# Semaphore layout for the chunked image load that feeds the patch-embedding matmuls in a two-block ViT tower kernel

A Trainium2 kernel in raw Bass, reviewed for correctness before it was run.

## The reference

~~~python
import numpy as np
import jax
import jax.numpy as jnp
def _softmax(x, axis=-1):
    return jax.nn.softmax(x, axis=axis)
def _gelu(x):
    return jax.nn.gelu(x, approximate=True)
def _silu(x):
    return jax.nn.silu(x)
def _sigmoid(x):
    return jax.nn.sigmoid(x)
def _layernorm(x, axis=-1, eps=1e-05):
    m = jnp.mean(x, axis=axis, keepdims=True)
    v = jnp.var(x, axis=axis, keepdims=True)
    return (x - m) / jnp.sqrt(v + eps)
def _scatter_add(tgt, idx, src, axis=0):
    return tgt.at[idx].add(src)
def _segment_sum(src, seg, n):
    return jax.ops.segment_sum(src, seg, n)
kernel_name = 'mk_vit_tower_d2_tok_img256_r4_5aeefe'
def setup_inputs(seed: int=0):
    np.random.seed(seed)
    _w = jnp.asarray
    def _rec_inputs():
        import jax
        import jax.numpy as jnp
        _rk = jax.random.key(seed)
        x = -0.0003702 + 0.999946 * jax.random.normal(jax.random.fold_in(_rk, 1), (128, 1, 84, 84), jnp.float32)
        return x
    x = _rec_inputs()
    def _L0_tok_setup():
        import jax, jax.numpy as jnp
        import numpy as np
        PH, PW = (64, 25)
        SH, SW = (64, 12)
        def _unfold(x, ph, pw, sh, sw):
            B, C, H, W = x.shape
            nh = (H - ph) // sh + 1
            nw = (W - pw) // sw + 1
            rows = jnp.arange(nh)[:, None] * sh + jnp.arange(ph)[None, :]
            cols = jnp.arange(nw)[:, None] * sw + jnp.arange(pw)[None, :]
            p = x[:, :, rows, :]
            p = p[:, :, :, :, cols]
            p = jnp.transpose(p, (0, 2, 4, 1, 3, 5))
            return p.reshape(B, nh * nw, C * ph * pw)
        key = jax.random.key(seed)
        kx, kw = jax.random.split(key, 2)
        x = jax.random.normal(kx, (64, 1, 64, 1000), dtype=jnp.float32)
        in_dim = 1 * PH * PW
        weight = jax.random.normal(kw, (in_dim, 64), dtype=jnp.float32) / np.sqrt(in_dim).astype(np.float32)
        bias = jnp.zeros((64,), dtype=jnp.float32)
        return {'x': x, 'weight': weight, 'bias': bias}
    _L0_tok_all = _L0_tok_setup()
    _L0_tok_in = {k: v for k, v in _L0_tok_all.items() if k in ('weight', 'bias')}
    del _L0_tok_all
    def _L0_attn_setup():
        import jax, jax.numpy as jnp
        import numpy as np
        B, N, D = (8, 512, 64)
        key = jax.random.key(seed)
        k1, k2, k3, k4 = jax.random.split(key, 4)
        s = D ** (-0.5)
        return {'x': jax.random.normal(k1, (B, N, D), dtype=jnp.float32), 'Wq': jax.random.normal(k2, (D, D), dtype=jnp.float32) * s, 'Wk': jax.random.normal(k3, (D, D), dtype=jnp.float32) * s, 'Wv': jax.random.normal(k4, (D, D), dtype=jnp.float32) * s}
    _L0_attn_all = _L0_attn_setup()
    _L0_attn_in = {k: v for k, v in _L0_attn_all.items() if k in ('Wq', 'Wk', 'Wv')}
    del _L0_attn_all
    def _L0_ffn_setup():
        import jax, jax.numpy as jnp
        import numpy as np
        B, S, H, NH, NE = (4, 256, 64, 4, 4)
        D = H // NH
        EPS = 1e-08
        def layernorm(x, g, b):
            m = jnp.mean(x, axis=-1, keepdims=True)
            v = jnp.mean((x - m) ** 2, axis=-1, keepdims=True)
            return (x - m) / jnp.sqrt(v + EPS) * g + b
        key = jax.random.key(seed)
        ks = jax.random.split(key, 18)
        sc = 0.05
        return {'x': jax.random.normal(ks[0], (B, S, H), jnp.float32), 'hl_w': jax.random.normal(ks[1], (NH, D, H), jnp.float32) * sc, 'hl_b': jax.random.normal(ks[2], (NH, D), jnp.float32) * sc, 'wq': jax.random.normal(ks[3], (NH, NE, D, D), jnp.float32) * sc, 'wk': jax.random.normal(ks[4], (NH, D, D), jnp.float32) * sc, 'wv': jax.random.normal(ks[5], (NH, D, D), jnp.float32) * sc, 'gate_w': jax.random.normal(ks[6], (NH, NE, NE * D), jnp.float32) * sc, 'gate_b': jax.random.normal(ks[7], (NH, NE), jnp.float32) * sc, 'ln_g': jnp.ones((D,), jnp.float32), 'ln_b': jnp.zeros((D,), jnp.float32), 'fc1_w': jax.random.normal(ks[8], (D, D), jnp.float32) * sc, 'fc1_b': jax.random.normal(ks[9], (D,), jnp.float32) * sc, 'fc2_w': jax.random.normal(ks[10], (D, D), jnp.float32) * sc, 'fc2_b': jax.random.normal(ks[11], (D,), jnp.float32) * sc, 'fnorm_g': jnp.ones((D,), jnp.float32), 'fnorm_b': jnp.zeros((D,), jnp.float32), 'fgate_w': jax.random.normal(ks[12], (NH, H), jnp.float32) * sc}
    _L0_ffn_all = _L0_ffn_setup()
    _L0_ffn_in = {k: v for k, v in _L0_ffn_all.items() if k in ('hl_w', 'hl_b', 'wq', 'wk', 'wv', 'gate_w', 'gate_b', 'ln_g', 'ln_b', 'fc1_w', 'fc1_b', 'fc2_w', 'fc2_b', 'fnorm_g', 'fnorm_b', 'fgate_w')}
    del _L0_ffn_all
    def _L1_attn_setup():
        import jax, jax.numpy as jnp
        import numpy as np
        EMBED_DIM = 64
        B, S = (4, 2048)
        key = jax.random.key(seed)
        ks = jax.random.split(key, 9)
        d = EMBED_DIM
        s = 1.0 / np.sqrt(d)
        return {'x': jax.random.normal(ks[0], (B, S, d), dtype=jnp.float32), 'Wq': jax.random.uniform(ks[1], (d, d), jnp.float32, -s, s), 'bq': jax.random.uniform(ks[2], (d,), jnp.float32, -s, s), 'Wk': jax.random.uniform(ks[3], (d, d), jnp.float32, -s, s), 'bk': jax.random.uniform(ks[4], (d,), jnp.float32, -s, s), 'Wv': jax.random.uniform(ks[5], (d, d), jnp.float32, -s, s), 'bv': jax.random.uniform(ks[6], (d,), jnp.float32, -s, s), 'Wo': jax.random.uniform(ks[7], (d, d), jnp.float32, -s, s), 'bo': jax.random.uniform(ks[8], (d,), jnp.float32, -s, s)}
    _L1_attn_all = _L1_attn_setup()
    _L1_attn_in = {k: v for k, v in _L1_attn_all.items() if k in ('Wq', 'bq', 'Wk', 'bk', 'Wv', 'bv', 'Wo', 'bo')}
    del _L1_attn_all
    def _L1_ffn_setup():
        import jax, jax.numpy as jnp
        import numpy as np
        C = 64
        HID = 256
        E = 8
        TEMP = 1.0
        key = jax.random.key(seed)
        ks = jax.random.split(key, 7)
        x = jax.random.normal(ks[0], (8, 4096, C), dtype=jnp.float32)
        W1 = jax.random.normal(ks[1], (C, HID), dtype=jnp.float32) * 0.02
        b1 = jnp.zeros((HID,), dtype=jnp.float32)
        Wg = jax.random.normal(ks[2], (HID, E), dtype=jnp.float32) * 0.02
        bg = jnp.zeros((E,), dtype=jnp.float32)
        Wd = jax.random.normal(ks[3], (E, HID, C), dtype=jnp.float32) * 0.02
        bd = jnp.zeros((E, C), dtype=jnp.float32)
        return {'x': x, 'W1': W1, 'b1': b1, 'Wg': Wg, 'bg': bg, 'Wd': Wd, 'bd': bd}
    _L1_ffn_all = _L1_ffn_setup()
    _L1_ffn_in = {k: v for k, v in _L1_ffn_all.items() if k in ('W1', 'b1', 'Wg', 'bg', 'Wd', 'bd')}
    del _L1_ffn_all
    return {'x': x, 'L0_tok_weight': _L0_tok_in['weight'], 'L0_tok_bias': _L0_tok_in['bias'], 'L0_attn_Wq': _L0_attn_in['Wq'], 'L0_attn_Wk': _L0_attn_in['Wk'], 'L0_attn_Wv': _L0_attn_in['Wv'], 'L0_ffn_hl_w': _L0_ffn_in['hl_w'], 'L0_ffn_hl_b': _L0_ffn_in['hl_b'], 'L0_ffn_wq': _L0_ffn_in['wq'], 'L0_ffn_wk': _L0_ffn_in['wk'], 'L0_ffn_wv': _L0_ffn_in['wv'], 'L0_ffn_gate_w': _L0_ffn_in['gate_w'], 'L0_ffn_gate_b': _L0_ffn_in['gate_b'], 'L0_ffn_ln_g': _L0_ffn_in['ln_g'], 'L0_ffn_ln_b': _L0_ffn_in['ln_b'], 'L0_ffn_fc1_w': _L0_ffn_in['fc1_w'], 'L0_ffn_fc1_b': _L0_ffn_in['fc1_b'], 'L0_ffn_fc2_w': _L0_ffn_in['fc2_w'], 'L0_ffn_fc2_b': _L0_ffn_in['fc2_b'], 'L0_ffn_fnorm_g': _L0_ffn_in['fnorm_g'], 'L0_ffn_fnorm_b': _L0_ffn_in['fnorm_b'], 'L0_ffn_fgate_w': _L0_ffn_in['fgate_w'], 'L1_attn_Wq': _L1_attn_in['Wq'], 'L1_attn_bq': _L1_attn_in['bq'], 'L1_attn_Wk': _L1_attn_in['Wk'], 'L1_attn_bk': _L1_attn_in['bk'], 'L1_attn_Wv': _L1_attn_in['Wv'], 'L1_attn_bv': _L1_attn_in['bv'], 'L1_attn_Wo': _L1_attn_in['Wo'], 'L1_attn_bo': _L1_attn_in['bo'], 'L1_ffn_W1': _L1_ffn_in['W1'], 'L1_ffn_b1': _L1_ffn_in['b1'], 'L1_ffn_Wg': _L1_ffn_in['Wg'], 'L1_ffn_bg': _L1_ffn_in['bg'], 'L1_ffn_Wd': _L1_ffn_in['Wd'], 'L1_ffn_bd': _L1_ffn_in['bd']}
def reference(x, L0_tok_weight, L0_tok_bias, L0_attn_Wq, L0_attn_Wk, L0_attn_Wv, L0_ffn_hl_w, L0_ffn_hl_b, L0_ffn_wq, L0_ffn_wk, L0_ffn_wv, L0_ffn_gate_w, L0_ffn_gate_b, L0_ffn_ln_g, L0_ffn_ln_b, L0_ffn_fc1_w, L0_ffn_fc1_b, L0_ffn_fc2_w, L0_ffn_fc2_b, L0_ffn_fnorm_g, L0_ffn_fnorm_b, L0_ffn_fgate_w, L1_attn_Wq, L1_attn_bq, L1_attn_Wk, L1_attn_bk, L1_attn_Wv, L1_attn_bv, L1_attn_Wo, L1_attn_bo, L1_ffn_W1, L1_ffn_b1, L1_ffn_Wg, L1_ffn_bg, L1_ffn_Wd, L1_ffn_bd):
    import jax
    import jax.numpy as jnp
    def _L0_tok_ref(x, weight, bias):
        import jax, jax.numpy as jnp
        import numpy as np
        PH, PW = (64, 25)
        SH, SW = (64, 12)
        def _unfold(x, ph, pw, sh, sw):
            B, C, H, W = x.shape
            nh = (H - ph) // sh + 1
            nw = (W - pw) // sw + 1
            rows = jnp.arange(nh)[:, None] * sh + jnp.arange(ph)[None, :]
            cols = jnp.arange(nw)[:, None] * sw + jnp.arange(pw)[None, :]
            p = x[:, :, rows, :]
            p = p[:, :, :, :, cols]
            p = jnp.transpose(p, (0, 2, 4, 1, 3, 5))
            return p.reshape(B, nh * nw, C * ph * pw)
        p = _unfold(x, PH, PW, SH, SW)
        return jax.nn.gelu(jnp.einsum('bnk,kd->bnd', p, weight) + bias, approximate=False)
    def _L0_attn_ref(x, Wq, Wk, Wv):
        import jax, jax.numpy as jnp
        import numpy as np
        B, N, D = (8, 512, 64)
        q = jnp.einsum('bnd,ed->bne', x, Wq)
        k = jnp.einsum('bnd,ed->bne', x, Wk)
        v = jnp.einsum('bnd,ed->bne', x, Wv)
        energy = jnp.einsum('bqd,bkd->bqk', q, k)
        scaling = jnp.asarray(x.shape[-1] ** (-0.5), x.dtype)
        att = jax.nn.softmax(energy, axis=-1) * scaling
        out = jnp.einsum('bqk,bkv->bqv', att, v)
        return out
    def _L0_ffn_ref(x, hl_w, hl_b, wq, wk, wv, gate_w, gate_b, ln_g, ln_b, fc1_w, fc1_b, fc2_w, fc2_b, fnorm_g, fnorm_b, fgate_w):
        import jax, jax.numpy as jnp
        import numpy as np
        B, S, H, NH, NE = (4, 256, 64, 4, 4)
        D = H // NH
        EPS = 1e-08
        def layernorm(x, g, b):
            m = jnp.mean(x, axis=-1, keepdims=True)
            v = jnp.mean((x - m) ** 2, axis=-1, keepdims=True)
            return (x - m) / jnp.sqrt(v + EPS) * g + b
        b, s, h = x.shape
        nh, d, _ = wk.shape
        ne = wq.shape[1]
        sx = jnp.einsum('bsh,ndh->bnsd', x, hl_w) + hl_b[None, :, None, :]
        pad = sx == 0
        q = jnp.einsum('bnsd,neod->bneso', sx, wq)
        k = jnp.einsum('bnsd,nod->bnso', sx, wk)
        v = jnp.einsum('bnsd,nod->bnso', sx, wv)
        causal = jnp.where(jnp.tril(jnp.ones((s, s), bool)), 0.0, -jnp.inf).astype(x.dtype)
        scores = jnp.einsum('bnesd,bntd->bnest', q, k) * d ** 0.5 + causal
        att = jax.nn.softmax(scores, axis=-1)
        qkv = jnp.einsum('bnest,bntd->bnesd', att, v)
        qkv = jnp.where(pad[:, :, None], 0.0, qkv)
        out = jnp.transpose(qkv, (0, 1, 3, 2, 4)).reshape(b, nh, s, ne * d)
        gs = jax.nn.softmax(jnp.einsum('bnsf,nef->bnse', out, gate_w) + gate_b[None, :, None, :], axis=-1)
        mixed = jnp.einsum('bnsed,bnse->bnsd', out.reshape(b, nh, s, ne, d), gs)
        resid = sx[jnp.arange(nh), jnp.arange(nh)]
        hn = layernorm(mixed + resid, ln_g, ln_b)
        f_n = jnp.transpose(hn, (0, 2, 1, 3)).reshape(b, s, h)
        fx = f_n.reshape(b, s, nh, d)
        pm = fx == 0
        hx = jnp.where(pm, 0.0, fx @ fc1_w.T + fc1_b)
        hx = jax.nn.relu(hx)
        hx = jnp.where(pm, 0.0, hx @ fc2_w.T + fc2_b)
        hx = layernorm(hx + fx, fnorm_g, fnorm_b)
        fout = hx.reshape(b, s, h)
        fg = jax.nn.softmax(fout @ fgate_w.T, axis=-1)
        return (fout.reshape(b, s, nh, d) * fg[..., None]).reshape(b, s, h)
    def _L1_attn_ref(x, Wq, bq, Wk, bk, Wv, bv, Wo, bo):
        import jax, jax.numpy as jnp
        import numpy as np
        EMBED_DIM = 64
        B, S = (4, 2048)
        d = x.shape[-1]
        scaling = d ** (-0.5)
        q = x @ Wq.T + bq
        k = x @ Wk.T + bk
        v = x @ Wv.T + bv
        scores = jnp.einsum('bsd,btd->bst', q, k) * scaling
        weights = jax.nn.softmax(scores, axis=-1)
        attn = jnp.einsum('bst,btd->bsd', weights, v)
        return attn @ Wo.T + bo
    def _L1_ffn_ref(x, W1, b1, Wg, bg, Wd, bd):
        import jax, jax.numpy as jnp
        import numpy as np
        C = 64
        HID = 256
        E = 8
        TEMP = 1.0
        orig_shape = x.shape
        xf = x.reshape(-1, orig_shape[-1])
        H = jax.nn.gelu(xf @ W1 + b1, approximate=False)
        probs = jax.nn.softmax((H @ Wg + bg) / TEMP, axis=-1)
        assign = jnp.argmax(probs, axis=-1)
        out = jnp.zeros_like(xf)
        for e in range(Wd.shape[0]):
            y = H @ Wd[e] + bd[e]
            sel = (assign == e)[:, None]
            out = out + jnp.where(sel, probs[:, e:e + 1] * y, 0.0)
        return out.reshape(orig_shape)
    h = _L0_tok_ref(x, L0_tok_weight, L0_tok_bias)
    h = h + _L0_attn_ref(_layernorm(h, axis=-1), L0_attn_Wq, L0_attn_Wk, L0_attn_Wv)
    h = h + _L0_ffn_ref(_layernorm(h, axis=-1), L0_ffn_hl_w, L0_ffn_hl_b, L0_ffn_wq, L0_ffn_wk, L0_ffn_wv, L0_ffn_gate_w, L0_ffn_gate_b, L0_ffn_ln_g, L0_ffn_ln_b, L0_ffn_fc1_w, L0_ffn_fc1_b, L0_ffn_fc2_w, L0_ffn_fc2_b, L0_ffn_fnorm_g, L0_ffn_fnorm_b, L0_ffn_fgate_w)
    h = h + _L1_attn_ref(_layernorm(h, axis=-1), L1_attn_Wq, L1_attn_bq, L1_attn_Wk, L1_attn_bk, L1_attn_Wv, L1_attn_bv, L1_attn_Wo, L1_attn_bo)
    h = h + _L1_ffn_ref(_layernorm(h, axis=-1), L1_ffn_W1, L1_ffn_b1, L1_ffn_Wg, L1_ffn_bg, L1_ffn_Wd, L1_ffn_bd)
    return h
_drawn_inputs = setup_inputs
def setup_inputs(seed=0):
    import zlib
    import numpy as np
    out = dict(_drawn_inputs(seed))
    spreads = {'L0_tok_bias': (0.0, 0.1),
     'L0_ffn_ln_g': (1.0, 0.2),
     'L0_ffn_ln_b': (0.0, 0.1),
     'L0_ffn_fnorm_g': (1.0, 0.2),
     'L0_ffn_fnorm_b': (0.0, 0.1),
     'L1_ffn_b1': (0.0, 0.61),
     'L1_ffn_bg': (0.0, 0.347),
     'L1_ffn_bd': (0.0, 0.401)}
    factors = {'L0_ffn_wq': 8.0,
     'L0_ffn_wk': 8.0,
     'L0_ffn_gate_w': 32.154,
     'L0_ffn_gate_b': 22.578,
     'L0_ffn_fc1_w': 4.679,
     'L0_ffn_fc1_b': 8.0,
     'L0_ffn_fc2_w': 3.914,
     'L1_attn_bq': 7.997,
     'L1_attn_bk': 64.0,
     'L1_ffn_W1': 3.65,
     'L1_ffn_Wg': 3.935,
     'L1_ffn_Wd': 8.0}
    for name, (base, spread) in spreads.items():
        noise = np.random.default_rng([zlib.crc32(name.encode()), seed]).standard_normal(out[name].shape)
        drawn = base * np.exp(spread * noise) if base else spread * noise
        out[name] = jnp.asarray(drawn.astype(out[name].dtype))
    for name, factor in factors.items():
        out[name] = (out[name] * factor).astype(out[name].dtype)
    return out
~~~

## The kernel before

This version failed with a semaphore race:

~~~text
SemaphoreRace: PE (I-81) waits for semaphore $101 x_in >= 16, which can be met by SP (I-53) (incremented it to 16) and also by SP (I-58) (incremented it to 96): on hardware the wait may pass after either.
~~~

~~~python
import concourse.bass as bass
from concourse import mybir
from contextlib import ExitStack
B, S, D = 128, 5, 64
PH, PW, SW = 64, 25, 12
PAIRS = (SW * (S - 1) + PW + 1) // 2
STEPS = SW // 2
NH, DH, NE = 4, 16, 4
HID, E = 256, 8
KC = HID // 128
EPS, EPS_FFN = 1e-5, 1e-8
S0 = 3
W128 = {}
_at = 0
for _n, _c in (("ident", 128), ("wg", KC * E), ("gate_w", 2 * NE * NH), ("onehot", NH * 128), ("gate_b", NE * NH),
               ("ln_g", D), ("ln_b", D), ("fn_g", D), ("fn_b", D), ("fgate", NH * D), ("bg", E), ("first", E),
               ("bd", S * D)):
    W128[_n] = (_at, _c)
    _at += _c
N128 = _at
W65 = {}
_at = 0
for _n, _c in (("a0_q", D), ("a0_k", D), ("a0_v", D), ("hl_t", D + 1), ("hl", D), ("bd_v", D), ("bd_q", NE * D),
               ("bd_k", D), ("fc1", D), ("fc2", D), ("a1_q", D + 1), ("a1_k", D + 1), ("a1_v", D + 1),
               ("a1_o", D), ("w1", HID), ("bo", D), ("tok_b", S * D), ("ones", 128)):
    W65[_n] = (_at, _c)
    _at += _c
N65 = _at
def vit_tower_kernel(nc: bass.Bass, x: bass.AP, w_tok: bass.AP, w128: bass.AP, w65: bass.AP, wd: bass.AP,
                     out: bass.AP):
    fp32 = mybir.dt.float32
    ALU = mybir.AluOpType
    ACT = mybir.ActivationFunctionType
    X = mybir.AxisListType.X
    ctx = ExitStack()
    with ctx:
        def sb(name, shape):
            return ctx.enter_context(nc.sbuf_tensor(name, shape, fp32))
        def sem(name):
            return ctx.enter_context(nc.semaphore(name))
        x_sb = sb("x_sb", [128, PAIRS, B])
        wt_sb = sb("wt_sb", [128, D + STEPS * 2 * D])
        c128 = sb("c128", [128, N128])
        c65 = sb("c65", [65, N65])
        wd_sb = sb("wd_sb", [128, KC, E * D])
        t0q = sb("t0q", [D, 2 * D])
        t1q = sb("t1q", [D + 1, 2 * D + 1])
        mq = sb("mq", [D, NE * D])
        wf = sb("wf", [D + 1, 2 * D + NE * D])
        h = sb("h", [B, S, D])
        st = sb("st", [B, S, 6])
        ag = sb("ag", [B, S, 2])
        lnv = sb("lnv", [B, S])
        rstd = sb("rstd", [B, S])
        xc = sb("xc", [B, S, D])
        xa = sb("xa", [B, S, D + 1])
        aT = sb("aT", [D + 1, S, B])
        prod = sb("prod", [B, S * S * (D + 1)])
        sc = sb("sc", [B, S, S])
        mx = sb("mx", [B, S])
        p = sb("p", [B, S, S])
        sm = sb("sm", [B, S])
        att = sb("att", [B, S, D])
        sxv = sb("sxv", [B, S, 2 * D])
        fprod = sb("fprod", [B, S * NE * D])
        fs = sb("fs", [B, S, S, NE * NH])
        fm = sb("fm", [B, S, NE * NH])
        fp = sb("fp", [B, S, S, NE * NH])
        fr = sb("fr", [B, S, NE * NH])
        notpad = sb("notpad", [B, S, D])
        om = sb("om", [B, S, NE * D])
        omT = sb("omT", [128, 2 * S, B])
        lg = sb("lg", [B, S, NE * NH])
        gm = sb("gm", [B, S, NH])
        gs = sb("gs", [B, S, NE * NH])
        gr = sb("gr", [B, S, NH])
        y = sb("y", [B, S * NH, DH])
        yc = sb("yc", [B, S * NH, DH])
        sq = sb("sq", [B, S * NH, DH])
        s1 = sb("s1", [B, S * NH])
        s2 = sb("s2", [B, S * NH])
        ls = sb("ls", [B, S * NH])
        rs = sb("rs", [B, S * NH])
        f1 = sb("f1", [B, S, D + 1])
        m1 = sb("m1", [B, S, D])
        m1T = sb("m1T", [D, S, B])
        hT = sb("hT", [D + 1, S, B])
        fo = sb("fo", [B, S, D])
        fg = sb("fg", [B, S, NH])
        fgm = sb("fgm", [B, S])
        fge = sb("fge", [B, S, NH])
        fgr = sb("fgr", [B, S])
        gT = sb("gT", [128, KC, S, B])
        ml = sb("ml", [B, S, E])
        mm_ = sb("mm_", [B, S])
        me = sb("me", [B, S, E])
        mr = sb("mr", [B, S])
        mp = sb("mp", [B, S, E])
        mt = sb("mt", [B, S, E])
        wsel = sb("wsel", [B, S, E])
        wselT = sb("wselT", [S * E, B])
        yprod = sb("yprod", [B, 2, E * D])
        ysum = sb("ysum", [B, S, D])
        fin = sb("fin", [B, S, D])
        c_eps = sb("c_eps", [128, 1])
        c_epsf = sb("c_epsf", [128, 1])
        bank = [ctx.enter_context(nc.psum_tensor(f"bank{i}", [128, 512], fp32)) for i in range(8)]
        def c1(name):
            a, n = W128[name]
            return c128[:, a:a + n]
        def c6(name, rows=65):
            a, n = W65[name]
            return c65[0:rows, a:a + n]
        ident = c1("ident")
        wt_in = sem("wt_in")
        x_in = sem("x_in")
        c128_in = sem("c128_in")
        c65_in = sem("c65_in")
        wd_in = sem("wd_in")
        tok_done = sem("tok_done")
        h_ready = sem("h_ready")
        var_ready = sem("var_ready")
        rstd_ready = sem("rstd_ready")
        xa_ready = sem("xa_ready")
        turned = sem("turned")
        aT_lo = sem("aT_lo")
        aT_hi = sem("aT_hi")
        prep_mm = sem("prep_mm")
        prep_cp = sem("prep_cp")
        prep_dve = sem("prep_dve")
        qv_ready = sem("qv_ready")
        sc_ready = sem("sc_ready")
        exp_ready = sem("exp_ready")
        fproj = sem("fproj")
        sxv_ready = sem("sxv_ready")
        resid_ready = sem("resid_ready")
        om_ready = sem("om_ready")
        om_turned = sem("om_turned")
        omT_a = sem("omT_a")
        omT_b = sem("omT_b")
        gate_ready = sem("gate_ready")
        fc1_ready = sem("fc1_ready")
        hT_ready = sem("hT_ready")
        fc2_ready = sem("fc2_ready")
        w1_ready = sem("w1_ready")
        gT_ready = sem("gT_ready")
        mlog_ready = sem("mlog_ready")
        y_ready = sem("y_ready")
        wsel_ready = sem("wsel_ready")
        wsel_turned = sem("wsel_turned")
        wselT_ready = sem("wselT_ready")
        base_ready = sem("base_ready")
        fin_ready = sem("fin_ready")
        out_done = sem("out_done")
        dve_step = sem("dve_step")
        act_step = sem("act_step")
        block = ctx.enter_context(nc.Block())
        @block.sync
        def _(sp):
            sp.dma_start(wt_sb[:, :], w_tok).then_inc(wt_in, 16)
            for m in range(STEPS):
                last = PAIRS if m == STEPS - 1 else STEPS * (m + 1)
                sp.dma_start(x_sb[:, STEPS * m:last, :], x[:, STEPS * m:last, :]).then_inc(x_in, 16)
            sp.dma_start(wd_sb[:, :, :], wd).then_inc(wd_in, 16)
            sp.wait_ge(fin_ready, 1)
            sp.dma_start(out, fin[:, :, :]).then_inc(out_done, 16)
            sp.wait_ge(out_done, 16)
        @block.gpsimd
        def _(pool):
            pass
        @block.tensor
        def _(pe):
            def mm(o, lhsT, rhs, start=True, stop=True, **k):
                return nc.tensor.matmul(o, lhsT, rhs, start=start, stop=stop, **k)
            pe.wait_ge(c65_in, 16)
            mm(bank[3][0:D, 0:D], c6("a0_q", D), c6("a0_k", D))
            last = None
            for e in range(NE):
                a = W65["bd_q"][0] + e * D
                last = mm(bank[4][0:D, e * D:(e + 1) * D], c65[0:D, a:a + D], c6("bd_k", D))
            mm(bank[5][0:D + 1, 0:D + 1], c6("a1_q", D), c6("a1_k", D))
            mm(bank[5][0:D + 1, D + 1:2 * D + 1], c6("a1_v", D), c6("a1_o", D))
            mm(bank[6][0:D + 1, 0:D], c6("hl_t", D), c6("bd_v", D)).then_inc(prep_mm, 1)
            pe.wait_ge(prep_cp, 2)
            mm(bank[7][0:D + 1, 0:NE * D], c6("hl_t", D), mq[:, :]).then_inc(prep_mm, 1)
            h_ps = bank[0]
            mm(h_ps[:, 0:S * D], c6("ones", 1), c6("tok_b", 1), stop=False, skip_group_check=True)
            pe.wait_ge(wt_in, 16)
            for q in range(PAIRS):
                m, j = divmod(q, STEPS)
                if j == 0 and m < STEPS:
                    pe.wait_ge(x_in, 16 * (m + 1))
                lo = m - 2 if j == 0 else m - 1
                hi = m
                w0 = 0 if j == 0 else D + 2 * D * j
                if lo < 0:
                    w0 -= lo * D
                    lo = 0
                hi = min(hi, S - 1)
                n = hi - lo + 1
                last = mm(h_ps[:, lo * D:(hi + 1) * D], x_sb[:, q, :], wt_sb[:, w0:w0 + n * D],
                          start=False, stop=(q == PAIRS - 1), skip_group_check=True)
            last.then_inc(tok_done, 1)
            def turn(src, rows, k):
                for s in range(S):
                    o = bank[1][0:rows, s * B:(s + 1) * B] if s < S0 else bank[2][0:rows, (s - S0) * B:(s - S0 + 1) * B]
                    t = nc.tensor.transpose(o, src[:, s, 0:rows], ident)
                    if s in (S0 - 1, S - 1):
                        t.then_inc(turned, 1)
            def attention(rows, w, cols):
                for s in range(S):
                    if s == 0:
                        pass
                    o = bank[3][:, s * cols:(s + 1) * cols] if s < S0 else bank[4][:, (s - S0) * cols:(s - S0 + 1) * cols]
                    t = mm(o, aT[0:rows, s, :], w)
                    if s in (S0 - 1, S - 1):
                        t.then_inc(qv_ready, 1)
            pe.wait_ge(c128_in, 16)
            pe.wait_ge(xa_ready, 1)
            turn(xa, D + 1, 0)
            pe.wait_ge(aT_lo, 1)
            pe.wait_ge(aT_hi, 1)
            pe.wait_ge(prep_cp, 6)
            pe.wait_ge(prep_dve, 2)
            attention(D, t0q[:, :], 2 * D)
            pe.wait_ge(xa_ready, 2)
            turn(xa, D + 1, 1)
            pe.wait_ge(aT_lo, 2)
            pe.wait_ge(aT_hi, 2)
            for s in range(S):
                mm(bank[3 + s][:, 0:2 * D + NE * D], aT[:, s, :], wf[:, :]).then_inc(fproj, 1)
            pe.wait_ge(sxv_ready, S)
            for n in range(NH):
                a = W128["onehot"][0] + n * 128
                last = mm(bank[0][:, n * S * DH:(n + 1) * S * DH], c128[0:NH, a:a + 128],
                          sxv[0:NH, :, n * DH:(n + 1) * DH])
            last.then_inc(resid_ready, 1)
            for s in range(S):
                pe.wait_ge(om_ready, s + 1)
                for c in range(2):
                    i = 2 * s + c
                    t = nc.tensor.transpose(bank[3 + i // 4][:, (i % 4) * B:(i % 4 + 1) * B],
                                            om[:, s, c * 128:(c + 1) * 128], ident)
                    if i in (3, 7, 9):
                        t.then_inc(om_turned, 1)
            for s in range(S):
                for c in range(2):
                    i = 2 * s + c
                    if i == 0:
                        pe.wait_ge(omT_a, 1)
                    if i == 4:
                        pe.wait_ge(omT_b, 1)
                    if i == 8:
                        pe.wait_ge(omT_a, 2)
                    a = W128["gate_w"][0] + c * NE * NH
                    last = mm(bank[1][:, s * NE * NH:(s + 1) * NE * NH], omT[:, i, :], c128[:, a:a + NE * NH],
                              start=(c == 0), stop=(c == 1))
            last.then_inc(gate_ready, 1)
            pe.wait_ge(xa_ready, 3)
            turn(f1, D + 1, 2)
            pe.wait_ge(aT_lo, 3)
            mm(bank[3][0:D, 0:S0 * B], c6("fc1"), aT[:, 0:S0, :]).then_inc(fc1_ready, 1)
            pe.wait_ge(aT_hi, 3)
            mm(bank[4][0:D, 0:(S - S0) * B], c6("fc1"), aT[:, S0:S, :]).then_inc(fc1_ready, 1)
            pe.wait_ge(hT_ready, 2)
            for s in range(S):
                last = mm(bank[5][:, s * D:(s + 1) * D], hT[:, s, :], c6("fc2"))
            last.then_inc(fc2_ready, 1)
            pe.wait_ge(xa_ready, 4)
            turn(xa, D + 1, 3)
            pe.wait_ge(aT_lo, 4)
            pe.wait_ge(aT_hi, 4)
            attention(D + 1, t1q[:, :], 2 * D + 1)
            pe.wait_ge(xa_ready, 5)
            turn(xa, D + 1, 4)
            pe.wait_ge(aT_lo, 5)
            pe.wait_ge(aT_hi, 5)
            w1 = W65["w1"][0]
            for c in range(KC):
                wc = c65[:, w1 + c * 128:w1 + (c + 1) * 128]
                mm(bank[3 + 2 * c][:, 0:S0 * B], wc, aT[:, 0:S0, :]).then_inc(w1_ready, 1)
                mm(bank[4 + 2 * c][:, 0:(S - S0) * B], wc, aT[:, S0:S, :]).then_inc(w1_ready, 1)
            pe.wait_ge(gT_ready, 4)
            wg = W128["wg"][0]
            for s in range(S):
                for c in range(KC):
                    last = mm(bank[0][:, s * E:(s + 1) * E], gT[:, c, s, :], c128[:, wg + c * E:wg + (c + 1) * E],
                              start=(c == 0), stop=(c == KC - 1))
            last.then_inc(mlog_ready, 1)
            pe.wait_ge(wd_in, 16)
            for s in range(S):
                for c in range(KC):
                    last = mm(bank[1 + s][:, :], gT[:, c, s, :], wd_sb[:, c, :], start=(c == 0), stop=(c == KC - 1))
                last.then_inc(y_ready, 1)
                if s == 1:
                    pe.wait_ge(wsel_ready, 1)
                    nc.tensor.transpose(bank[7][0:S * E, 0:B], wsel[:, :, :].rearrange("b s e -> b (s e)"),
                                        ident).then_inc(wsel_turned, 1)
                    mm(bank[6][:, 0:S * D], ident, h[:, :, :], stop=False)
                    pe.wait_ge(wselT_ready, 1)
                    mm(bank[6][:, 0:S * D], wselT[:, :], c1("bd")[0:S * E, :], start=False).then_inc(base_ready, 1)
        @block.scalar
        def _(act):
            steps = [0]
            def link(ins):
                steps[0] += 1
                ins.then_inc(act_step, 1)
                act.wait_ge(act_step, steps[0])
            act.dma_start(c65[:, :], w65).then_inc(c65_in, 16)
            act.dma_start(c128[:, :], w128).then_inc(c128_in, 16)
            nc.scalar.preload_act_table_set("gelu_and_others")
            act.wait_ge(prep_mm, 1)
            nc.scalar.copy(t0q[:, 0:D], bank[3][0:D, 0:D]).then_inc(prep_cp, 1)
            nc.scalar.copy(mq[:, :], bank[4][0:D, 0:NE * D]).then_inc(prep_cp, 1)
            nc.scalar.copy(wf[:, D:2 * D], bank[6][0:D + 1, 0:D]).then_inc(prep_cp, 1)
            nc.scalar.copy(wf[:, 0:D], c6("hl")).then_inc(prep_cp, 1)
            nc.scalar.copy(t0q[:, D:2 * D], c6("a0_v", D)).then_inc(prep_cp, 1)
            act.wait_ge(prep_mm, 2)
            nc.scalar.copy(wf[:, 2 * D:], bank[7][0:D + 1, 0:NE * D]).then_inc(prep_cp, 1)
            act.wait_ge(tok_done, 1)
            nc.scalar.activation(h[:, :, :], bank[0][:, 0:S * D].rearrange("b (s d) -> b s d", d=D),
                                 ACT.Gelu).then_inc(h_ready, 1)
            nc.scalar.preload_act_table_set("natural_log_exp_and_others")
            def inverse_std(k, out_, tmp, var, scale, eps):
                act.wait_ge(var_ready, k)
                link(nc.scalar.activation(tmp, var, ACT.Ln, bias=eps[:, :], scale=scale))
                nc.scalar.activation(out_, tmp, ACT.Exp, scale=-0.5).then_inc(rstd_ready, 1)
            def evacuate_turned(k):
                act.wait_ge(turned, 2 * k - 1)
                nc.scalar.copy(aT[:, 0:S0, :], bank[1][0:D + 1, 0:S0 * B].rearrange("d (s b) -> d s b", b=B)
                               ).then_inc(aT_lo, 1)
            def exponent(k, out_, in_, scale=1.0):
                act.wait_ge(sc_ready, k)
                nc.scalar.activation(out_, in_, ACT.Exp, scale=scale).then_inc(exp_ready, 1)
            inverse_std(1, rstd[:, :], lnv[:, :], ag[:, :, 1], 1.0, c_eps)
            evacuate_turned(1)
            exponent(1, p[:, :, :], sc[:, :, :])
            inverse_std(2, rstd[:, :], lnv[:, :], ag[:, :, 1], 1.0, c_eps)
            evacuate_turned(2)
            for s in range(S):
                act.wait_ge(fproj, s + 1)
                nc.scalar.copy(sxv[:, s, :], bank[3 + s][:, 0:2 * D]).then_inc(sxv_ready, 1)
            exponent(2, fp[:, :, :, :], fs[:, :, :, :], scale=float(DH) ** 0.5)
            act.wait_ge(om_turned, 1)
            nc.scalar.copy(omT[:, 0:4, :], bank[3][:, :].rearrange("p (i b) -> p i b", b=B)).then_inc(omT_a, 1)
            act.wait_ge(om_turned, 3)
            nc.scalar.copy(omT[:, 8:10, :], bank[5][:, 0:2 * B].rearrange("p (i b) -> p i b", b=B)).then_inc(omT_a, 1)
            exponent(3, gs[:, :, :], lg[:, :, :])
            inverse_std(3, rs[:, :], ls[:, :], s2[:, :], 1.0 / DH, c_epsf)
            evacuate_turned(3)
            inverse_std(4, rs[:, :], ls[:, :], s2[:, :], 1.0 / DH, c_epsf)
            exponent(4, fge[:, :, :], fg[:, :, :])
            inverse_std(5, rstd[:, :], lnv[:, :], ag[:, :, 1], 1.0, c_eps)
            evacuate_turned(4)
            exponent(5, p[:, :, :], sc[:, :, :], scale=float(D) ** -0.5)
            inverse_std(6, rstd[:, :], lnv[:, :], ag[:, :, 1], 1.0, c_eps)
            nc.scalar.preload_act_table_set("gelu_and_others")
            evacuate_turned(5)
            for c in range(KC):
                act.wait_ge(w1_ready, 2 * c + 1)
                nc.scalar.activation(gT[:, c, 0:S0, :], bank[3 + 2 * c][:, 0:S0 * B].rearrange("p (s b) -> p s b", b=B),
                                     ACT.Gelu).then_inc(gT_ready, 1)
                act.wait_ge(w1_ready, 2 * c + 2)
                nc.scalar.activation(gT[:, c, S0:S, :],
                                     bank[4 + 2 * c][:, 0:(S - S0) * B].rearrange("p (s b) -> p s b", b=B),
                                     ACT.Gelu).then_inc(gT_ready, 1)
            nc.scalar.preload_act_table_set("natural_log_exp_and_others")
            exponent(6, me[:, :, :], mt[:, :, :])
            act.wait_ge(wsel_turned, 1)
            nc.scalar.copy(wselT[:, :], bank[7][0:S * E, 0:B]).then_inc(wselT_ready, 1)
        @block.vector
        def _(dve):
            V = nc.vector
            steps = [0]
            def link(ins):
                steps[0] += 1
                ins.then_inc(dve_step, 1)
                dve.wait_ge(dve_step, steps[0])
            def over(ap, n, at):
                shape = list(ap.shape)
                return ap.unsqueeze(at).broadcast_to(shape[:at] + [n] + shape[at:])
            link(V.memset(xa[:, :, D:D + 1], 1.0))
            link(V.memset(f1[:, :, D:D + 1], 1.0))
            link(V.memset(hT[D:D + 1, :, :], 1.0))
            link(V.memset(fs[:, :, :, :], -1e30))
            V.memset(c_eps[:, :], EPS)
            link(V.memset(c_epsf[:, :], EPS_FFN))
            dve.wait_ge(prep_mm, 1)
            V.tensor_copy(t1q[:, 0:D + 1], bank[5][0:D + 1, 0:D + 1]).then_inc(prep_dve, 1)
            V.tensor_tensor(t1q[:, D + 1:], bank[5][0:D + 1, D + 1:2 * D + 1], c6("bo"), ALU.add).then_inc(prep_dve, 1)
            def normalise(k_h, k_var, k_rstd):
                for s in range(S):
                    last = V.bn_stats(st[:, s, :], h[:, s, :])
                link(last)
                for s in range(S):
                    last = V.bn_aggr(ag[:, s, :], st[:, s, :])
                last.then_inc(var_ready, 1)
                dve.wait_ge(var_ready, k_var)
                link(V.tensor_tensor(xc[:, :, :], h[:, :, :], over(ag[:, :, 0], D, 2), ALU.subtract))
                dve.wait_ge(rstd_ready, k_rstd)
                V.tensor_tensor(xa[:, :, 0:D], xc[:, :, :], over(rstd[:, :], D, 2), ALU.mult).then_inc(xa_ready, 1)
            def evacuate_turned(k):
                dve.wait_ge(turned, 2 * k)
                V.tensor_copy(aT[:, S0:S, :], bank[2][0:D + 1, 0:(S - S0) * B].rearrange("d (s b) -> d s b", b=B)
                              ).then_inc(aT_hi, 1)
            def attention(k, width, scale):
                cols = width + D
                for i, (a, b) in enumerate(((0, S0), (S0, S))):
                    dve.wait_ge(qv_ready, 2 * (k - 1) + i + 1)
                    n = b - a
                    qb = bank[3 + i][:, 0:n * cols].rearrange("b (s c) -> b s c", c=cols)[:, :, 0:width]
                    pr = prod[:, a * S * width:b * S * width].rearrange("b (s t d) -> b s t d", t=S, d=width)
                    link(V.tensor_tensor(pr, over(qb, S, 2), over(xa[:, :, 0:width], n, 1), ALU.mult))
                    link(V.tensor_reduce(sc[:, a:b, :], pr, X, ALU.add))
                link(V.tensor_reduce(mx[:, :], sc[:, :, :], X, ALU.max))
                V.tensor_tensor(sc[:, :, :], sc[:, :, :], over(mx[:, :], S, 2), ALU.subtract).then_inc(sc_ready, 1)
                dve.wait_ge(exp_ready, {1: 1, 2: 5}[k])
                link(V.tensor_reduce(sm[:, :], p[:, :, :], X, ALU.add))
                link(V.reciprocal(sm[:, :], sm[:, :]))
                link(V.scalar_tensor_tensor(p[:, :, :], p[:, :, :], scale, over(sm[:, :], S, 2), ALU.mult, ALU.mult))
                pr = prod[:, 0:S * S * D].rearrange("b (s t d) -> b s t d", t=S, d=D)
                for i, (a, b) in enumerate(((0, S0), (S0, S))):
                    n = b - a
                    vb = bank[3 + i][:, 0:n * cols].rearrange("b (s c) -> b s c", c=cols)[:, :, width:cols]
                    last = V.tensor_tensor(pr[:, :, a:b, :], over(vb, S, 1), over(p[:, :, a:b], D, 3), ALU.mult)
                link(last)
                link(V.tensor_reduce(att[:, :, :], pr.rearrange("b s t d -> b s d t"), X, ALU.add))
                link(V.tensor_tensor(h[:, :, :], h[:, :, :], att[:, :, :], ALU.add))
            def inner_norm(k_var, g, b, out_):
                link(V.tensor_reduce(s1[:, :], y[:, :, :], X, ALU.add))
                link(V.scalar_tensor_tensor(yc[:, :, :], over(s1[:, :], DH, 2), -1.0 / DH, y[:, :, :], ALU.mult, ALU.add))
                link(V.tensor_tensor(sq[:, :, :], yc[:, :, :], yc[:, :, :], ALU.mult))
                V.tensor_reduce(s2[:, :], sq[:, :, :], X, ALU.add).then_inc(var_ready, 1)
                dve.wait_ge(rstd_ready, k_var)
                link(V.tensor_tensor(yc[:, :, :], yc[:, :, :], over(rs[:, :], DH, 2), ALU.mult))
                ys = yc[:, :, :].rearrange("b (s n) d -> b s (n d)", n=NH)
                link(V.tensor_tensor(ys, ys, over(g, S, 1), ALU.mult))
                return V.tensor_tensor(out_, ys, over(b, S, 1), ALU.add)
            dve.wait_ge(h_ready, 1)
            normalise(1, 1, 1)
            evacuate_turned(1)
            attention(1, D, float(D) ** -0.5)
            normalise(2, 2, 2)
            evacuate_turned(2)
            for s in range(S):
                dve.wait_ge(sxv_ready, s + 1)
                n = s + 1
                q4 = bank[3 + s][:, 2 * D:2 * D + NE * D].rearrange("b (e c) -> b e c", e=NE)
                pr = fprod[:, 0:n * NE * D]
                link(V.tensor_tensor(pr.rearrange("b (e t c) -> b e t c", e=NE, c=D), over(q4, n, 2),
                                     over(sxv[:, 0:n, 0:D], NE, 1), ALU.mult))
                for e in range(NE):
                    last = V.tensor_reduce(fs[:, s, 0:n, e * NH:(e + 1) * NH],
                                           pr[:, e * n * D:(e + 1) * n * D].rearrange("b (t h d) -> b t h d", h=NH, d=DH),
                                           X, ALU.add)
                link(last)
            link(V.tensor_scalar(notpad[:, :, :], sxv[:, :, 0:D], 0.0, None, ALU.not_equal))
            link(V.tensor_reduce(fm[:, :, :], fs[:, :, :, :].rearrange("b s t c -> b s c t"), X, ALU.max))
            V.tensor_tensor(fs[:, :, :, :], fs[:, :, :, :], over(fm[:, :, :], S, 2), ALU.subtract).then_inc(sc_ready, 1)
            dve.wait_ge(exp_ready, 2)
            link(V.tensor_reduce(fr[:, :, :], fp[:, :, :, :].rearrange("b s t c -> b s c t"), X, ALU.add))
            link(V.reciprocal(fr[:, :, :], fr[:, :, :]))
            link(V.tensor_tensor(fp[:, :, :, :], fp[:, :, :, :], over(fr[:, :, :], S, 2), ALU.mult))
            for s in range(S):
                n = s + 1
                pr = fprod[:, 0:n * NE * D].rearrange("b (t c) -> b t c", t=n)
                for t in range(n):
                    v4 = sxv[:, t, D:2 * D].rearrange("b (h d) -> b h d", h=NH)
                    p4 = fp[:, s, t, :].rearrange("b (e h) -> b e h", h=NH)
                    last = V.tensor_tensor(pr[:, t, :].rearrange("b (e h d) -> b e h d", e=NE, h=NH),
                                           over(v4, NE, 1), over(p4, DH, 3), ALU.mult)
                link(last)
                link(V.tensor_reduce(om[:, s, :], pr.rearrange("b t c -> b c t"), X, ALU.add))
                o4 = om[:, s, :].rearrange("b (e c) -> b e c", e=NE)
                V.tensor_tensor(o4, o4, over(notpad[:, s, :], NE, 1), ALU.mult).then_inc(om_ready, 1)
            dve.wait_ge(om_turned, 2)
            V.tensor_copy(omT[:, 4:8, :], bank[4][:, :].rearrange("p (i b) -> p i b", b=B)).then_inc(omT_b, 1)
            dve.wait_ge(gate_ready, 1)
            link(V.tensor_tensor(lg[:, :, :], bank[1][:, 0:S * NE * NH].rearrange("b (s c) -> b s c", s=S),
                                 over(c1("gate_b"), S, 1), ALU.add))
            lgv = lg[:, :, :].rearrange("b s (e h) -> b s h e", h=NH)
            link(V.tensor_reduce(gm[:, :, :], lgv, X, ALU.max))
            V.tensor_tensor(lg[:, :, :].rearrange("b s (e h) -> b s e h", h=NH),
                            lg[:, :, :].rearrange("b s (e h) -> b s e h", h=NH), over(gm[:, :, :], NE, 2),
                            ALU.subtract).then_inc(sc_ready, 1)
            dve.wait_ge(exp_ready, 3)
            link(V.tensor_reduce(gr[:, :, :], gs[:, :, :].rearrange("b s (e h) -> b s h e", h=NH), X, ALU.add))
            link(V.reciprocal(gr[:, :, :], gr[:, :, :]))
            g4 = gs[:, :, :].rearrange("b s (e h) -> b s e h", h=NH)
            link(V.tensor_tensor(g4, g4, over(gr[:, :, :], NE, 2), ALU.mult))
            o3 = om[:, :, :].rearrange("b s (c d) -> b (s c) d", d=DH)
            pr = fprod[:, 0:S * NE * D]
            link(V.tensor_tensor(pr.rearrange("b (c d) -> b c d", d=DH), o3,
                                 over(gs[:, :, :].rearrange("b s c -> b (s c)"), DH, 2), ALU.mult))
            yv = y[:, :, :].rearrange("b (s n) d -> b s (n d)", n=NH)
            link(V.tensor_reduce(yv, pr.rearrange("b (s e c) -> b s c e", s=S, e=NE), X, ALU.add))
            dve.wait_ge(resid_ready, 1)
            y4 = y[:, :, :].rearrange("b (s n) d -> b s n d", n=NH)
            link(V.tensor_tensor(y4, y4, bank[0][:, 0:S * D].rearrange("b (n s d) -> b s n d", n=NH, s=S), ALU.add))
            inner_norm(3, c1("ln_g"), c1("ln_b"), f1[:, :, 0:D]).then_inc(xa_ready, 1)
            dve.wait_ge(xa_ready, 3)
            evacuate_turned(3)
            V.tensor_scalar(m1[:, :, :], f1[:, :, 0:D], 0.0, None, ALU.not_equal)
            dve.wait_ge(aT_lo, 3)
            dve.wait_ge(aT_hi, 3)
            link(V.tensor_scalar(m1T[:, :, :], aT[0:D, :, :], 0.0, None, ALU.not_equal))
            dve.wait_ge(fc1_ready, 1)
            V.scalar_tensor_tensor(hT[0:D, 0:S0, :], bank[3][0:D, 0:S0 * B].rearrange("d (s b) -> d s b", b=B), 0.0,
                                   m1T[:, 0:S0, :], ALU.max, ALU.mult).then_inc(hT_ready, 1)
            dve.wait_ge(fc1_ready, 2)
            V.scalar_tensor_tensor(hT[0:D, S0:S, :], bank[4][0:D, 0:(S - S0) * B].rearrange("d (s b) -> d s b", b=B), 0.0,
                                   m1T[:, S0:S, :], ALU.max, ALU.mult).then_inc(hT_ready, 1)
            dve.wait_ge(fc2_ready, 1)
            link(V.tensor_tensor(yv, bank[5][:, 0:S * D].rearrange("b (s d) -> b s d", s=S), m1[:, :, :], ALU.mult))
            link(V.tensor_tensor(yv, yv, f1[:, :, 0:D], ALU.add))
            link(inner_norm(4, c1("fn_g"), c1("fn_b"), fo[:, :, :]))
            pr = fprod[:, 0:S * NH * D].rearrange("b (s n c) -> b s n c", s=S, n=NH)
            link(V.tensor_tensor(pr, over(fo[:, :, :], NH, 2),
                                 over(c1("fgate").rearrange("b (n c) -> b n c", n=NH), S, 1), ALU.mult))
            link(V.tensor_reduce(fg[:, :, :], pr, X, ALU.add))
            link(V.tensor_reduce(fgm[:, :], fg[:, :, :], X, ALU.max))
            V.tensor_tensor(fg[:, :, :], fg[:, :, :], over(fgm[:, :], NH, 2), ALU.subtract).then_inc(sc_ready, 1)
            dve.wait_ge(exp_ready, 4)
            link(V.tensor_reduce(fgr[:, :], fge[:, :, :], X, ALU.add))
            link(V.reciprocal(fgr[:, :], fgr[:, :]))
            link(V.tensor_tensor(fge[:, :, :], fge[:, :, :], over(fgr[:, :], NH, 2), ALU.mult))
            fo3 = fo[:, :, :].rearrange("b s (n d) -> b (s n) d", n=NH)
            link(V.tensor_tensor(yc[:, :, :], fo3, over(fge[:, :, :].rearrange("b s n -> b (s n)"), DH, 2), ALU.mult))
            link(V.tensor_tensor(h[:, :, :], h[:, :, :], yc[:, :, :].rearrange("b (s n) d -> b s (n d)", n=NH), ALU.add))
            normalise(3, 5, 5)
            evacuate_turned(4)
            attention(2, D + 1, 1.0)
            normalise(4, 6, 6)
            evacuate_turned(5)
            dve.wait_ge(mlog_ready, 1)
            link(V.tensor_tensor(ml[:, :, :], bank[0][:, 0:S * E].rearrange("b (s e) -> b s e", s=S),
                                 over(c1("bg"), S, 1), ALU.add))
            link(V.tensor_reduce(mm_[:, :], ml[:, :, :], X, ALU.max))
            V.tensor_tensor(mt[:, :, :], ml[:, :, :], over(mm_[:, :], E, 2), ALU.subtract).then_inc(sc_ready, 1)
            dve.wait_ge(exp_ready, 6)
            link(V.tensor_reduce(mr[:, :], me[:, :, :], X, ALU.add))
            link(V.reciprocal(mr[:, :], mr[:, :]))
            link(V.tensor_tensor(mp[:, :, :], me[:, :, :], over(mr[:, :], E, 2), ALU.mult))
            link(V.tensor_reduce(mm_[:, :], mp[:, :, :], X, ALU.max))
            link(V.tensor_tensor(mt[:, :, :], mp[:, :, :], over(mm_[:, :], E, 2), ALU.is_equal))
            link(V.tensor_tensor(mt[:, :, :], mt[:, :, :], over(c1("first"), S, 1), ALU.mult))
            link(V.tensor_reduce(mm_[:, :], mt[:, :, :], X, ALU.max))
            link(V.tensor_tensor(mt[:, :, :], mt[:, :, :], over(mm_[:, :], E, 2), ALU.is_equal))
            V.tensor_tensor(wsel[:, :, :], mt[:, :, :], mp[:, :, :], ALU.mult).then_inc(wsel_ready, 1)
            dve.wait_ge(wsel_ready, 1)
            for s in range(S):
                dve.wait_ge(y_ready, s + 1)
                pr = yprod[:, s % 2, :].rearrange("b (e c) -> b e c", e=E)
                link(V.tensor_tensor(pr, bank[1 + s][:, :].rearrange("b (e c) -> b e c", e=E),
                                     over(wsel[:, s, :], D, 2), ALU.mult))
                link(V.tensor_reduce(ysum[:, s, :], pr.rearrange("b e c -> b c e"), X, ALU.add))
            dve.wait_ge(base_ready, 1)
            V.tensor_tensor(fin[:, :, :], bank[6][:, 0:S * D].rearrange("b (s d) -> b s d", s=S), ysum[:, :, :],
                            ALU.add).then_inc(fin_ready, 1)
def kernel(**inputs):
    import numpy as np
    import concourse.bacc as _bacc
    from concourse import mybir as _mybir
    from concourse.bass_utils import run_bass_kernel_spmd as _run
    i = {k: np.asarray(v) for k, v in inputs.items()}
    f = np.float32
    x = i["x"][:, 0, :PH, :2 * PAIRS].reshape(B, PH, PAIRS, 2).transpose(3, 1, 2, 0).reshape(128, PAIRS, B)
    wt = i["L0_tok_weight"].reshape(PH, PW, D)
    tok = np.zeros((2, PH, D + STEPS * 2 * D), f)
    tok[0, :, 0:D] = wt[:, PW - 1]
    for j in range(STEPS):
        for c in range(2):
            a = D + 2 * D * j
            tok[c, :, a:a + D] = wt[:, SW + 2 * j + c]
            tok[c, :, a + D:a + 2 * D] = wt[:, 2 * j + c]
    tok = tok.reshape(128, -1)
    w128 = np.zeros((128, N128), f)
    w65 = np.zeros((65, N65), f)
    def put(pack, table, name, block, at=0):
        a = table[name][0] + at
        pack[:block.shape[0], a:a + block.shape[1]] = block
    put(w128, W128, "ident", np.eye(128, dtype=f))
    put(w128, W128, "wg", i["L1_ffn_Wg"].reshape(KC, 128, E).transpose(1, 0, 2).reshape(128, -1))
    gw = np.zeros((NE, NH, DH, NE, NH), f)
    gate_w = i["L0_ffn_gate_w"].reshape(NH, NE, NE, DH)
    for n in range(NH):
        gw[:, n, :, :, n] = gate_w[n].transpose(1, 2, 0)
    put(w128, W128, "gate_w", gw.reshape(2, 128, NE * NH).transpose(1, 0, 2).reshape(128, -1))
    put(w128, W128, "onehot", np.repeat(np.eye(NH, dtype=f), 128, axis=1))
    put(w128, W128, "gate_b", np.broadcast_to(i["L0_ffn_gate_b"].T.reshape(1, -1), (128, NE * NH)))
    for n, src in (("ln_g", "ln_g"), ("ln_b", "ln_b"), ("fn_g", "fnorm_g"), ("fn_b", "fnorm_b")):
        put(w128, W128, n, np.broadcast_to(np.tile(i["L0_ffn_" + src], NH)[None], (128, D)))
    put(w128, W128, "fgate", np.broadcast_to(i["L0_ffn_fgate_w"].reshape(1, -1), (128, NH * D)))
    put(w128, W128, "bg", np.broadcast_to(i["L1_ffn_bg"][None], (128, E)))
    put(w128, W128, "first", np.broadcast_to(np.arange(E, 0, -1, dtype=f)[None], (128, E)))
    bd = np.zeros((S, E, S, D), f)
    for s in range(S):
        bd[s, :, s, :] = i["L1_ffn_bd"]
    put(w128, W128, "bd", bd.reshape(S * E, S * D))
    def heads(w):
        m = np.zeros((NH, DH, NH, DH), f)
        for n in range(NH):
            m[n, :, n, :] = w[n]
        return m.reshape(D, D)
    def same(w):
        return heads(np.broadcast_to(w, (NH, DH, DH)))
    def col(a, b):
        return np.concatenate([a, b.reshape(-1, 1)], axis=1)
    def row(a, b):
        return np.concatenate([a, b.reshape(1, -1)], axis=0)
    put(w65, W65, "a0_q", i["L0_attn_Wq"])
    put(w65, W65, "a0_k", i["L0_attn_Wk"])
    put(w65, W65, "a0_v", i["L0_attn_Wv"].T)
    hl = i["L0_ffn_hl_w"].reshape(D, D)
    put(w65, W65, "hl_t", col(hl, i["L0_ffn_hl_b"].reshape(-1)))
    put(w65, W65, "hl", row(hl.T, i["L0_ffn_hl_b"].reshape(-1)))
    put(w65, W65, "bd_v", heads(i["L0_ffn_wv"].transpose(0, 2, 1)))
    for e in range(NE):
        put(w65, W65, "bd_q", heads(i["L0_ffn_wq"][:, e]), e * D)
    put(w65, W65, "bd_k", heads(i["L0_ffn_wk"]))
    put(w65, W65, "fc1", row(same(i["L0_ffn_fc1_w"].T), np.tile(i["L0_ffn_fc1_b"], NH)))
    put(w65, W65, "fc2", row(same(i["L0_ffn_fc2_w"].T), np.tile(i["L0_ffn_fc2_b"], NH)))
    put(w65, W65, "a1_q", col(i["L1_attn_Wq"], i["L1_attn_bq"]))
    put(w65, W65, "a1_k", col(i["L1_attn_Wk"], i["L1_attn_bk"]))
    put(w65, W65, "a1_v", col(i["L1_attn_Wv"], i["L1_attn_bv"]))
    put(w65, W65, "a1_o", i["L1_attn_Wo"].T)
    put(w65, W65, "w1", row(i["L1_ffn_W1"], i["L1_ffn_b1"]))
    put(w65, W65, "bo", row(np.zeros((D, D), f), i["L1_attn_bo"]))
    put(w65, W65, "tok_b", np.tile(i["L0_tok_bias"], S)[None])
    put(w65, W65, "ones", np.ones((1, 128), f))
    wd = i["L1_ffn_Wd"].transpose(1, 0, 2).reshape(KC, 128, E * D).transpose(1, 0, 2)
    nc = _bacc.Bacc("TRN2", target_bir_lowering=False, num_devices=1)
    arrays, args = {}, []
    for name, a in (("x", x), ("w_tok", tok), ("w128", w128), ("w65", w65), ("wd", wd)):
        arrays[f"in_{name}"] = np.ascontiguousarray(a)
        args.append(nc.dram_tensor(f"in_{name}", a.shape, _mybir.dt.from_np(a.dtype), kind="ExternalInput").ap())
    args.append(nc.dram_tensor("out_0", (B, S, D), _mybir.dt.from_np(np.dtype(f)), kind="ExternalOutput").ap())
    vit_tower_kernel(nc, *args)
    r = _run(nc, [arrays], core_ids=[0])
    return r.results[0]["out_0"]
~~~

## The change

The kernel runs the whole two-block tower on one core with hand-written semaphores. The image is loaded in six column chunks so that the patch-embedding matmuls can start on the first chunk while the rest are in flight. Each chunk now has its own semaphore, and TensorE waits for the one that belongs to the chunk it is about to read. The rest of the pipeline (two attentions, the mixed-head block and the routed experts) is unchanged.

~~~diff
--- before.py
+++ after.py
@@ -112,9 +112,9 @@
             a, n = W65[name]
             return c65[0:rows, a:a + n]
         ident = c1("ident")
         wt_in = sem("wt_in")
-        x_in = sem("x_in")
+        x_in = [sem(f"x_in{m}") for m in range(STEPS)]
         c128_in = sem("c128_in")
         c65_in = sem("c65_in")
         wd_in = sem("wd_in")
         tok_done = sem("tok_done")
@@ -159,9 +159,9 @@
         def _(sp):
             sp.dma_start(wt_sb[:, :], w_tok).then_inc(wt_in, 16)
             for m in range(STEPS):
                 last = PAIRS if m == STEPS - 1 else STEPS * (m + 1)
-                sp.dma_start(x_sb[:, STEPS * m:last, :], x[:, STEPS * m:last, :]).then_inc(x_in, 16)
+                sp.dma_start(x_sb[:, STEPS * m:last, :], x[:, STEPS * m:last, :]).then_inc(x_in[m], 16)
             sp.dma_start(wd_sb[:, :, :], wd).then_inc(wd_in, 16)
             sp.wait_ge(fin_ready, 1)
             sp.dma_start(out, fin[:, :, :]).then_inc(out_done, 16)
             sp.wait_ge(out_done, 16)
@@ -188,9 +188,9 @@
             pe.wait_ge(wt_in, 16)
             for q in range(PAIRS):
                 m, j = divmod(q, STEPS)
                 if j == 0 and m < STEPS:
-                    pe.wait_ge(x_in, 16 * (m + 1))
+                    pe.wait_ge(x_in[m], 16)
                 lo = m - 2 if j == 0 else m - 1
                 hi = m
                 w0 = 0 if j == 0 else D + 2 * D * j
                 if lo < 0:
~~~

## The check

The check is the build for the chip, then a run in the instruction-level simulator with its race detector on. The run must end, and the outputs must be finite and agree with the reference within bounds. The ways it can end:

A. it passes
B. a data race: two accesses to the same memory (SBUF, PSUM or DRAM) that nothing orders, a PSUM bank conflict among them
C. a semaphore race: a wait that different increments can meet, or an increment or clear that is not ordered with a wait and can change what the wait sees
D. deadlock or hang: instructions wait on each other for ever, whether the build finds the cycle, the simulator stops, or the run times out
E. NaN or inf turns up in an output or on the way
F. wrong values: finite, but they differ from the reference by more than the check allows
G. a read of memory that was never written or still holds another tile's data, or an access out of bounds
H. the build refuses the kernel: no space, an operand or instruction that the hardware rules do not allow, or a check of the builder such as low-precision accumulation
I. the chip stops the program with an error

## The review, before the run

**Changed code.** `PAIRS` is 37 and `STEPS` is 6. The loads cover pairs 0:6, 6:12, 12:18, 18:24, 24:30 and 30:37, each adding 16 to its own `x_in[m]`. TensorE runs `pe.wait_ge(x_in[m], 16)` at q = 0, 6, 12, 18, 24 and 30. At q = 36, m is 6 and `m < STEPS` skips the wait, but pair 36 lies in chunk 5, already waited for. Every semaphore gets one DMA and one matching wait, so the shared count is gone. `wt_in`, `c65_in`, `c128_in`, `wd_in` and `out_done` also serve one DMA each. The total is about 48 semaphores.

**Other semaphores.** Each remaining one is raised by a single in-order engine.
- `var_ready`, `rstd_ready`, `sc_ready` and `exp_ready` each reach 6. The waits use 1 to 6 in order, with attention taking `{1: 1, 2: 5}`.
- `turned` reaches 10; ACT waits for 2k-1 and DVE for 2k.
- `xa_ready` goes 1 to 5, where 3 comes from `inner_norm(3, ...)`.
- `qv_ready` goes 1 to 4, `prep_cp` reaches 6, `om_turned` 3 and `omT_a` 2. All match their waits.

**Same-engine reads after writes.** The Trainium skill page on the Vector engine says a DVE write is not safely visible to the next DVE op without a semaphore. `link` covers most cases.
- The unlinked `xa` write is read in `attention` after `wait_ge(turned, 2 * k)`. PE raises that only after `xa_ready`.
- `f1` has `dve.wait_ge(xa_ready, 3)`.
- `om` for s = 4 is covered through `gate_ready`.
- `m1` precedes the linked `m1T`.
- ACT links Ln before Exp.

**PSUM banks.**
- Prep: ACT reads banks 3, 4, 6 and 7, and DVE reads 5. PE reuses them after `prep_cp` 6 and `prep_dve` 2.
- Turns: ACT reads bank 1 and DVE bank 2. PE waits for `aT_lo` and `aT_hi`.
- FFN projection: ACT copies `sxv` from bank 3+s, and DVE reads that bank only after `sxv_ready` s+1.
- Head outputs: ACT reads banks 3 and 5, DVE reads 4, and PE waits for `omT_a` and `omT_b`.
- Experts: banks 3 to 6 are free after `gT_ready` 4. Banks 1 to 5 then take the expert outputs, while 6 and 7 take the base sum and the `wsel` transpose.

No bank has two engines on it unordered.

**Accumulation groups.** Bank 0 is opened by the bias matmul over all 320 columns, then gets `start=False` adds. Gate and router groups run c = 0 and c = 1 back to back in their columns, so clearing the written-bits harms no open group.

**Buffers reused.** `aT` is overwritten only after a later `turned`, which follows PE's last read. DVE's `m1T` read precedes `xa_ready` 4. `rstd`, `rs`, `p`, `sc`, `mt` and `fprod` are ordered by their handshakes.

**Deadlock.** PE stops at s = 1 for `wsel_ready`. DVE produces it from `mlog_ready` and `exp_ready` 6, neither needing later expert outputs. ACT then meets `wsel_turned` and raises `wselT_ready`. No cycle.

**Layout and initialisation.** For pair q, tokens m-2, m-1 and m take weight columns 24, 12+2j+c and 2j+c, and the clipping of `lo` and `hi` agrees. Column 73 has zero weight. The ones columns of `xa` and `f1` and row 64 of `hT` are set. `fs` starts at -1e30; scaled by 4 it stays finite and its Exp is 0. The residual broadcast picks batch n, head n, as the reference does. The folded attention products, `gate_w` packing and `bd` rows match.

**Numerics.** Everything is fp32. The large `bk` adds a score term constant over keys, of a few tens, costing about 1e-5. The expert choice takes the first maximum; only a near tie could flip.

**Least trust.** The sections after the token matmuls, which the earlier failure may have kept from being tested. Their handshakes close on reading, and numerics near an argmax tie are the remaining doubt.

A 86%, B 4%, C 3%, D 1%, E 1%, F 3%, G 1%, H 1%, I 0%.

Forecast: A

## The result

The version passed the check.

## Why

**The changed load.** The earlier run decides this place. The race detector reported that TensorE's wait on `x_in >= 16` could be met by SP's I-53 (count 16) or by I-58 (count 96). Six loads shared one count, so a value of 16 did not say which chunk had landed. The page "DMA: Bandwidth & Descriptors" of the Trainium skill gives the hardware reason: a DMA raises its semaphore in parts as its engines finish. A later DMA's early parts can therefore fill the count that an earlier one still owes.

Now each load ends in `.then_inc(x_in[m], 16)`. TensorE runs `pe.wait_ge(x_in[m], 16)` at q = 0, 6, 12, 18, 24 and 30, just before the first matmul on that chunk. One DMA raises each semaphore, so 16 has one meaning. The tail also holds: q = 36 gives m = 6, the guard `m < STEPS` skips the wait, and pair 36 lies in the last load, 30:37.

**Slips that would have broken it (not run).**
- Keeping `16 * (m + 1)` would ask a semaphore that stops at 16 for 32 at m = 1, and TensorE would wait for ever.
- Dropping the guard would index `x_in[6]` in a list of six, and the build would stop in Python.
- Waiting on `x_in[0]` alone would leave the matmuls on later chunks unordered with their loads.

**Shared counts that are safe.** `var_ready`, `xa_ready`, `turned` and `exp_ready` also climb over several uses. Each is raised by compute instructions of one engine, so a given value names one instruction. `exp_ready` uses `{1: 1, 2: 5}[k]` because the second attention's Exp is the fifth. A wait for 2 there would already be met, and nothing would then order DVE's read of `p` after ACT's new write.

**Constants.** ACT and DVE never wait on `c65_in` or `c128_in`.
- ACT's copies of `c6("hl")` and `c6("a0_v", D)`, and DVE's read of `c6("bo")`, follow a wait on `prep_mm`. TensorE raises that only after `pe.wait_ge(c65_in, 16)`.
- DVE's reads of `gate_b`, `ln_g`, `fgate` and `bg` follow `gate_ready`, which TensorE raises after `pe.wait_ge(c128_in, 16)`.

**PSUM.** In the head projection ACT and DVE both read bank 3+s. `dve.wait_ge(sxv_ready, s + 1)` puts DVE after ACT's copy. The expert matmuls overwrite banks 3 to 5 only after `pe.wait_ge(gT_ready, 4)`, when ACT's Gelu reads are done. The base sum in bank 6 opens with `stop=False` and is joined by a `start=False` matmul. No other matmul touches bank 6 in between.

**Not settled.** The pass shows that outputs agreed within bounds on the inputs tried. It does not show how near any token is to a tie between experts, nor how much room the bounds left. The earlier message names only the `x_in` wait, so whether the rest of that version was sound is inferred from its being unchanged here.

## On a chip

By the page "ScalarE: Activation LUTs" of the Trainium skill, Exp on the chip is a table fit with errors measured up to 165 ULP. A token very close to a tie between two experts could then be routed differently from the reference, since the code selects with `ALU.is_equal` against the maximum. No chip run is shown.

## The review in hindsight

The forecast was right. The deciding step was the trip count: six loads, six semaphores, waits at q = 0, 6, 12, 18, 24 and 30, and the check that q = 36 falls in a chunk already waited for. The review then went through the sections behind the token matmuls instead of taking the fixed line as the whole question, and closed most banks and handshakes with a named semaphore.

It has a real gap. It lists `c65_in` and `c128_in` as serving one DMA each, but does not say why ACT and DVE, which read `c65` and `c128` with no wait on either, are safe. The answer lies in TensorE's waits before `prep_mm` and `gate_ready`. Without that step a suspicion of a data race on the constants stayed open on paper. The figure of 1e-5 for the cost of the large `bk` was also an estimate that no run above measures.

## What to carry to other kernels

When several DMAs in flight raise one semaphore, a partial count does not tell which of them has landed, so give each one its own semaphore and wait for its full 16. When splitting a shared semaphore, change the wait values along with the names, and check the last trip where the index may run past the list. A count raised by the compute instructions of one in-order engine, with each increment attached to the instruction itself and nothing else raising it, does not have this fault; check which instruction each waited value names. For an operand whose reader has no wait on its load, find the chain through another engine that orders it.
